# Earlier start of the token scatter into the sorted buffer on the GpSimd queue

A Trainium2 kernel in raw Bass, reviewed for correctness before it was run.

## The reference

~~~python
import numpy as np
import jax
import jax.numpy as jnp
def _softmax(x, axis=-1):
    return jax.nn.softmax(x, axis=axis)
def _gelu(x):
    return jax.nn.gelu(x, approximate=True)
def _silu(x):
    return jax.nn.silu(x)
def _sigmoid(x):
    return jax.nn.sigmoid(x)
def _layernorm(x, axis=-1, eps=1e-05):
    m = jnp.mean(x, axis=axis, keepdims=True)
    v = jnp.var(x, axis=axis, keepdims=True)
    return (x - m) / jnp.sqrt(v + eps)
def _scatter_add(tgt, idx, src, axis=0):
    return tgt.at[idx].add(src)
def _segment_sum(src, seg, n):
    return jax.ops.segment_sum(src, seg, n)
kernel_name = 'mk_flamingo_gated_d1_seqx_r4_4b00b1'
def setup_inputs(seed: int=0):
    np.random.seed(seed)
    _w = jnp.asarray
    def _rec_inputs():
        import jax
        import jax.numpy as jnp
        _rk = jax.random.key(seed)
        x = -0.0002928 + 1 * jax.random.normal(jax.random.fold_in(_rk, 1), (8, 256, 512), jnp.float32)
        _lenS = 256 - jax.random.randint(jax.random.fold_in(_rk, 7), (8,), 0, max(1, 256 // 4) + 1, jnp.int32)
        _lenS2 = 256 - jax.random.randint(jax.random.fold_in(_rk, 8), (8,), 0, max(1, 256 // 4) + 1, jnp.int32)
        fside_S2_0 = -0.00337071 + 1.01897 * jax.random.normal(jax.random.fold_in(_rk, 11), (256,), jnp.float32)
        _ctx_2048P = jax.random.normal(jax.random.fold_in(_rk, 12), (8, 16, 512), jnp.float32)
        _ctx_2048c = jax.random.dirichlet(jax.random.fold_in(_rk, 512), 0.3 * jnp.ones((16,), jnp.float32), (8, 256))
        _ctx_2048t = jnp.einsum('bsk,bkd->bsd', _ctx_2048c, _ctx_2048P)
        _ctx_2048t = _ctx_2048t * jax.lax.rsqrt(jnp.mean(jnp.square(_ctx_2048t)) + 1e-12) * 0.953939
        ctx_2048 = 0.000675642 + 1.00031 * (_ctx_2048t + 0.3 * jax.random.normal(jax.random.fold_in(_rk, 612), (8, 256, 512), jnp.float32))
        _g = jax.random.normal(jax.random.fold_in(_rk, 9001), (2, 1), jnp.float32)
        _g = jnp.sign(_g) * jnp.maximum(jnp.abs(_g), 1.0) + (_g == 0) * 1.0
        g_xattn = _g[0]
        g_ffn = _g[1]
        return (x, fside_S2_0, ctx_2048, g_xattn, g_ffn)
    x, fside_S2_0, ctx_2048, g_xattn, g_ffn = _rec_inputs()
    def _L0_xattn_setup():
        import jax, jax.numpy as jnp
        import numpy as np
        key = jax.random.key(seed)
        ks = jax.random.split(key, 5)
        B, D, L, NH = (2, 256, 512, 8)
        H = D // NH
        return {'v': jax.random.normal(ks[0], (B, D, L), jnp.float32), 'k': jax.random.normal(ks[1], (H, L), jnp.float32) * 0.1, 'bias': jax.random.normal(ks[2], (D,), jnp.float32), 'x1': jax.random.normal(ks[3], (B, D, L), jnp.float32), 'x2': jax.random.normal(ks[4], (B, D, L), jnp.float32), 'num_heads': NH}
    _L0_xattn_all = _L0_xattn_setup()
    _L0_xattn_in = {k: v for k, v in _L0_xattn_all.items() if k in ('k',)}
    del _L0_xattn_all
    def _L0_ffn_setup():
        import jax, jax.numpy as jnp
        import numpy as np
        SEQ, BS, H, I, E = (512, 4, 512, 1024, 8)
        key = jax.random.key(seed)
        ks = jax.random.split(key, 5)
        s = 0.02
        return {'hidden_states': jax.random.normal(ks[0], (SEQ, BS, H), dtype=jnp.float32), 'router_w': jax.random.normal(ks[1], (H, E), dtype=jnp.float32) * s, 'gate_w': jax.random.normal(ks[2], (E, H, I), dtype=jnp.float32) * s, 'up_w': jax.random.normal(ks[3], (E, H, I), dtype=jnp.float32) * s, 'down_w': jax.random.normal(ks[4], (E, I, H), dtype=jnp.float32) * s}
    _L0_ffn_all = _L0_ffn_setup()
    _L0_ffn_in = {k: v for k, v in _L0_ffn_all.items() if k in ('router_w', 'gate_w', 'up_w', 'down_w')}
    del _L0_ffn_all
    return {'x': x, 'fside_S2_0': fside_S2_0, 'ctx_2048': ctx_2048, 'g_xattn': g_xattn, 'g_ffn': g_ffn, 'L0_xattn_k': _L0_xattn_in['k'], 'L0_ffn_router_w': _L0_ffn_in['router_w'], 'L0_ffn_gate_w': _L0_ffn_in['gate_w'], 'L0_ffn_up_w': _L0_ffn_in['up_w'], 'L0_ffn_down_w': _L0_ffn_in['down_w']}
def reference(x, fside_S2_0, ctx_2048, g_xattn, g_ffn, L0_xattn_k, L0_ffn_router_w, L0_ffn_gate_w, L0_ffn_up_w, L0_ffn_down_w):
    import jax
    import jax.numpy as jnp
    def _L0_xattn_ref(v, k, bias, x1, x2, num_heads):
        import jax, jax.numpy as jnp
        import numpy as np
        B, D, L = v.shape
        H = D // num_heads
        fft_size = 2 * L
        vr = v.reshape(B, H, num_heads, L)
        x1r = x1.reshape(B, H, num_heads, L)
        x2r = x2.reshape(B, H, num_heads, L)
        kv = vr[:, :, :, None, :] * x2r[:, :, None, :, :]
        k_f = jnp.fft.rfft(k.astype(jnp.float32), n=fft_size)
        y = jnp.fft.irfft(jnp.fft.rfft(kv, n=fft_size) * k_f[None, :, None, None, :], n=fft_size)[..., :L]
        skip = bias.astype(jnp.float32).reshape(H, num_heads)[None, :, :, None, None]
        y = y + kv * skip
        out = jnp.einsum('bhijl,bhil->bhjl', y, x1r)
        return out.reshape(B, D, L)
    def _L0_ffn_ref(hidden_states, router_w, gate_w, up_w, down_w):
        import jax, jax.numpy as jnp
        import numpy as np
        SEQ, BS, H, I, E = (512, 4, 512, 1024, 8)
        router_logits = jnp.einsum('sbh,he->sbe', hidden_states, router_w)
        routing_indices = jnp.argmax(router_logits, axis=-1)
        routing_weights = jax.nn.sigmoid(jnp.max(router_logits, axis=-1))
        out = jnp.zeros_like(hidden_states)
        for e in range(E):
            mask = (routing_indices == e)[..., None]
            g = jnp.einsum('sbh,hi->sbi', hidden_states, gate_w[e])
            u = jnp.einsum('sbh,hi->sbi', hidden_states, up_w[e])
            y = jnp.einsum('sbi,ih->sbh', jax.nn.silu(g) * u, down_w[e])
            out = out + jnp.where(mask, y, jnp.zeros((), out.dtype))
        return out
    x = x + jnp.tanh(g_xattn[0]) * _L0_xattn_ref(_layernorm(x, axis=-1), L0_xattn_k, fside_S2_0, ctx_2048, ctx_2048, 8)
    x = x + jnp.tanh(g_ffn[0]) * _L0_ffn_ref(_layernorm(x, axis=-1), L0_ffn_router_w, L0_ffn_gate_w, L0_ffn_up_w, L0_ffn_down_w)
    return x
_drawn_inputs = setup_inputs
def setup_inputs(seed=0):
    import zlib
    import numpy as np
    out = dict(_drawn_inputs(seed))
    spreads = {}
    factors = {'L0_ffn_router_w': 4.076,
     'L0_ffn_gate_w': 3.901,
     'L0_ffn_up_w': 3.817,
     'L0_ffn_down_w': 3.818}
    for name, (base, spread) in spreads.items():
        noise = np.random.default_rng([zlib.crc32(name.encode()), seed]).standard_normal(out[name].shape)
        drawn = base * np.exp(spread * noise) if base else spread * noise
        out[name] = jnp.asarray(drawn.astype(out[name].dtype))
    for name, factor in factors.items():
        out[name] = (out[name] * factor).astype(out[name].dtype)
    return out
~~~

## The kernel before

This version passed the check below.

Parts that the change does not touch are left out, as marked.

~~~python
import concourse.bass as bass
from concourse import mybir
from contextlib import ExitStack
def flamingo_layer_kernel(
    nc: bass.Bass,
    x_rows: bass.AP,
    x_back: bass.AP,
    ctx_cols: bass.AP,
    ctx_back: bass.AP,
    skip: bass.AP,
    g_xattn: bass.AP,
    g_ffn: bass.AP,
    k: bass.AP,
    router_w: bass.AP,
    gate_w: bass.AP,
    up_w: bass.AP,
    down_w: bass.AP,
    out: bass.AP,
):
    f32 = mybir.dt.float32
    f32r = mybir.dt.float32r
    i32 = mybir.dt.int32
    bf16 = mybir.dt.bfloat16
    ALU = mybir.AluOpType
    ACT = mybir.ActivationFunctionType
    AX = mybir.AxisListType.X
    P = 128
    G, _, L = x_rows.shape
    H = k.shape[0]
    J = 8
    NB = P // (2 * J)
    LB = L // P
    COL = NB * J * J
    E, _, I = gate_w.shape
    IB = I // P
    TILES = G + E + 1
    G1 = G - 2
    SPARE = 2
    GS = G - 6
    SPACE = G1 + E + SPARE * E
    FILL = 3
    EPS = 1e-5
    ROWS = G * P
    NOBODY = 2 * ROWS
    KPAD = P + L
    ROW = L + 16
    CH = 4
    CW = LB * I // CH
    MW = CH * CW
    kparts = nc.dram_tensor("kparts", [H, 2, KPAD], f32)
    x2_dram = nc.dram_tensor("x2_dram", [G, P, L], f32)
    sorted_x = nc.dram_tensor("sorted_x", [FILL * (G - 2) * P, ROW], f32)
# ... lines 53 to 199 left out
    with ctx:
        def sem(name):
            return ctx.enter_context(nc.semaphore(name))
        psum = [ctx.enter_context(nc.psum_tensor(f"bank{n}", [P, 512], f32)) for n in range(4)]
        pairs = [ctx.enter_context(nc.psum_tensor(f"pair{n}", [P, 1024], f32)) for n in range(2)]
# ... lines 205 to 267 left out
        s_ln1 = sem("s_ln1")
        s_xnc = sem("s_xnc")
        s_zfill = sem("s_zfill")
        s_count_up = sem("s_count_up")
        s_choice = sem("s_choice")
# ... lines 273 to 307 left out
        GATE, UP, DOWN = range(3)
        ROUTE_STEPS = (4, 20, 24, 28, 41)
# ... lines 310 to 312 left out
        def pick_experts(dve, part, a, b):
            n = 0 if part == 0 else ROUTE_STEPS[1]
            V = nc.vector
# ... lines 316 to 346 left out
        def places_first(dve):
            n = ROUTE_STEPS[0]
            V = nc.vector
# ... lines 350 to 376 left out
        def places_last(dve):
            n = ROUTE_STEPS[2]
            V = nc.vector
# ... lines 380 to 390 left out
        def tile_table(dve):
            n = ROUTE_STEPS[3]
            V = nc.vector
# ... lines 394 to 417 left out
            V.tensor_copy(tile_q[:, :], tq_f[0:1, 0:TILES]).then_inc(s_tab, 1)
        def scatter(eng, groups):
            for g in groups:
                nc.gpsimd.indirect_dma_start(
# ... lines 422 to 479 left out
        s_out_end = sem("s_out_end")
        FIRST = 5
        def tiles(eng, body):
            eng.wait_ge(s_tab, 1)
            prior = eng.value_load(n_used[0:1, 0:1], min_val=G - 2, max_val=TILES - 2)
            last = eng.value_load(n_used[0:1, 1:2], min_val=G - 1, max_val=TILES - 1)
            body(0)
            with eng.Fori(1, TILES - 1) as t:
                with eng.If(t < last):
                    body(t)
            return last, prior
        def half_of(t, n):
            return t[:, n * (LB // 2):(n + 1) * (LB // 2), :].rearrange("p b t -> p (b t)")
        def flat(t):
            return t[:, :, :].rearrange("p b t -> p (b t)")
        with nc.Block() as block:
            @block.sync
            def _(eng):
                def rows(dram, g):
                    return dram[blk(g), :, :].rearrange("o p n -> (o p) n")
                def load_x(g, u, n):
                    wait(eng, s_xn, g - 1)
                    eng.dma_start(x_in[:, u, :], rows(x_back, g)).then_inc(s_x[u], 16)
                def load_cK(g, u):
                    wait(eng, s_kv, 2 * (g - 1))
                    eng.dma_start(cK[:, u, :], rows(ctx_back, g)).then_inc(s_cK[u], 16)
                def load_cT(g, u):
                    wait(eng, s_p, (g - 1) * 2 * LB)
                    wait(eng, s_skp, g - 1)
                    eng.dma_start(cT[:, u, :], rows(ctx_cols, g)).then_inc(s_c[u], 16)
                def load_t(g, u):
                    wait(eng, s_y, g * 2 * LB - 2 * LB)
                    back = bass.AP(kparts, 4 * g * KPAD + 1, [[1, P], [KPAD, 4], [1, L]])
                    eng.dma_start(strip[u][:, :, :].bitcast(f32), back).then_inc(s_t[u], 16)
                def load_t_first():
                    for hh, done in enumerate((s_tfirst, s_t[0])):
                        back = bass.AP(kparts, 2 * hh * KPAD + 1, [[1, P], [KPAD, 2], [1, L]])
                        eng.dma_start(strip[0][:, 2 * hh:2 * hh + 2, :].bitcast(f32), back).then_inc(done, 16)
                def store_x2(g, u):
                    eng.wait_ge(s_x2, g + 1)
                    eng.dma_start(rows(x2_dram, g), x_res[:, u, :]).then_inc(s_x2st[u], 16)
                def fill_rows(g):
                    eng.dma_start(sorted_x[blk(g - 1, FILL * P), :].rearrange("(k p) n -> p k n", p=P),
                                  fill[:, :].unsqueeze(1).broadcast_to([P, FILL, ROW])).then_inc(s_zfill, 16)
                def stage(g, u, n):
                    if known(g, lambda g: g < G - 2):
                        load_x(g + 2, u, n)
                    if known(g, lambda g: 0 < g < G - 1):
                        load_cK(g + 1, 1 - u)
                    if known(g, lambda g: g > 0):
                        load_cT(g, u)
                    if known(g, lambda g: g < G - 1):
                        load_t(g + 1, 1 - u)
                    if known(g, lambda g: g >= 2):
                        store_x2(g - 2, u)
                        eng.wait_ge(s_x2st[u], 16 * n)
                        eng.wait_ge(s_xn2, g - 1)
                    eng.dma_start(x_res[:, u, :], rows(x_rows, g)).then_inc(s_r[u], 16)
                    if known(g, lambda g: 1 <= g < G - 1):
                        fill_rows(g)
                    if isinstance(g, int) and g == G - 1:
                        eng.wait_ge(s_khi, 2 * G)
                        eng.wait_ge(s_klo, 2 * G)
                        eng.wait_ge(s_skip, 2 * G)
                        load_matrix(eng, GATE, 0)
                        eng.wait_ge(s_y, (G - 1) * 2 * LB)
                        eng.wait_ge(s_att, G - 1)
                        eng.wait_ge(s_xn, G)
                        for c in range(CH):
                            eng.dma_start(up_raw[c][:, :], weight_chunk(UP, 0, c)).then_inc(s_wup[c], 16)
                eng.dma_start(k_raw[:, :], k).then_inc(s_kin, 16)
                load_x(0, 0, 0)
                load_cK(0, 0)
                eng.wait_ge(s_const, 1)
                eng.dma_start(kparts[:, :, 0:P], fill[0:H, 0:2 * P].rearrange("h (s n) -> h s n", s=2))\
                   .then_inc(s_kout, 16)
                load_x(1, 1, 0)
                eng.wait_ge(s_khalf, 1)
                eng.dma_start(kparts[:, 0, P:KPAD], k_hi[:, :].bitcast(f32)).then_inc(s_kout, 16)
                eng.wait_ge(s_kpart, 1)
                eng.dma_start(kparts[:, 1, P:KPAD], k_lo[:, :].bitcast(f32)).then_inc(s_kout, 16)
                eng.wait_ge(s_kout, 48)
                load_t_first()
                load_cT(0, 0)
                load_cK(1, 1)
                eng.wait_ge(s_const, 2)
                stages(eng, stage)
                for g in (G - 2, G - 1):
                    store_x2(g, g % 2)
                eng.wait_ge(s_pos, 2)
                load_matrix(eng, DOWN, 0, GATE, 0)
                load_matrix(eng, GATE, 1, DOWN, 0)
                load_matrix(eng, UP, 1, GATE, 1)
                def load_three(q, before, q_before):
                    load_matrix(eng, GATE, q + 2, before, q_before)
                    load_matrix(eng, UP, q + 2, GATE, q + 2)
                    load_matrix(eng, DOWN, q + 1, UP, q + 2)
                load_three(0, UP, 1)
                with eng.Fori(1, E - 2) as q:
                    load_three(q, DOWN, q)
                load_matrix(eng, DOWN, E - 1, DOWN, E - 2)
                for u in range(2):
                    eng.wait_ge(s_x2st[u], 16 * (G // 2))
            @block.gpsimd
            def _(eng):
                nc.gpsimd.memset(fill[:, 0:L], 0.0).then_inc(s_const, 1)
                nc.gpsimd.memset(fill[:, L:ROW], float(NOBODY)).then_inc(s_const, 1)
                nc.gpsimd.memset(ident[:, :], 0.0).then_inc(s_const, 1)
                nc.gpsimd.memset(ones[:, :], 1.0).then_inc(s_const, 1)
                nc.gpsimd.memset(ones_b[:, :], 1.0).then_inc(s_const, 1)
                eng.wait_ge(s_const, 5)
                nc.gpsimd.affine_select(out=ident[:, :], in_=ident[:, :], compare_op=ALU.not_equal, fill=1.0,
                                        base=0, pattern=[[-1, P]], channel_multiplier=1).then_inc(s_const, 1)
                nc.gpsimd.affine_select(out=flip[:, :], in_=fill[:, 0:P], compare_op=ALU.not_equal, fill=1.0,
                                        base=1 - P, pattern=[[1, P]], channel_multiplier=1).then_inc(s_const, 1)
                nc.gpsimd.affine_select(out=upper_b[:, :], in_=ones_b[:, :], compare_op=ALU.is_gt, fill=0.0,
                                        base=0, pattern=[[1, P]], channel_multiplier=-1).then_inc(s_const, 1)
                nc.gpsimd.affine_select(out=upto[:, :, :], in_=ones[:, :].rearrange("p (a b) -> p a b", b=E),
                                        compare_op=ALU.is_ge, fill=0.0, base=0, pattern=[[1, E], [-1, E]],
                                        channel_multiplier=0).then_inc(s_const, 1)
                nc.gpsimd.affine_select(out=ahead[:, :, :], in_=ones[:, :].rearrange("p (a b) -> p a b", b=E),
                                        compare_op=ALU.is_gt, fill=0.0, base=0, pattern=[[1, E], [-1, E]],
                                        channel_multiplier=0).then_inc(s_const, 1)
                for t, base0, stride in ((e_minus, 1 - E, 1), (bounds, 0, P), (iota_t, 0, 1)):
                    nc.gpsimd.iota(t[:, :], pattern=[[stride, t.shape[1]]], base=base0, channel_multiplier=0,
                                   allow_small_or_imprecise_dtypes=True).then_inc(s_const, 1)
                nc.gpsimd.iota(xn_all[:, :, L:L + 1], pattern=[[P, G]], base=0, channel_multiplier=1,
                               allow_small_or_imprecise_dtypes=True).then_inc(s_const, 1)
                nc.gpsimd.memset(hot[:, G1:G + 1, :], 0.0).then_inc(s_const, 1)
                nc.gpsimd.memset(xn_rows[:, G * (L + 1):], 0.0).then_inc(s_const, 1)
                eng.wait_ge(s_kpart, 1)
                nc.gpsimd.iota(count_up[:, :], pattern=[[1, P]], base=0, channel_multiplier=0,
                               allow_small_or_imprecise_dtypes=True).then_inc(s_count_up, 1)
                def skip_first(g, u, hh):
                    h = 2 * g + hh
                    eng.wait_ge(s_kv, h + 1)
                    wait(eng, s_skw, g - 1)
                    v = vc[:, u, :].rearrange("p (a r) -> p a r", r=2 * J)[:, :, hh * J:(hh + 1) * J]
                    same = kv[:, hh, :].rearrange("p (a d) -> p a d", d=J * J)[:, :, ::J + 1]
                    s_g = skip_b[:, blk(g, 2 * J)][:, hh * J:(hh + 1) * J]
                    nc.gpsimd.tensor_tensor(v, same, s_g.unsqueeze(1).broadcast_to([P, LB * NB, J]), ALU.mult)\
                        .then_inc(s_skip, 1)
                def kv_low(g, u, hh):
                    h = 2 * g + hh
                    eng.wait_ge(s_khi, h + 1)
                    if hh == 0:
                        wait(eng, s_add2, g - 2)
                    wait(eng, s_y, (h - 3) * LB)
                    nc.gpsimd.tensor_tensor(kv_lo[u][:, hh, :], kv[:, hh, :], kv_hi[u][:, hh, :].bitcast(f32),
                                            ALU.subtract).then_inc(s_klo, 1)
                def second_low():
                    some = slice(LB * COL // 2, LB * COL)
                    eng.wait_ge(s_khi, 2)
                    nc.gpsimd.tensor_tensor(kv_lo[0][:, 1, some], kv[:, 1, some],
                                            kv_hi[0][:, 1, some].bitcast(f32), ALU.subtract).then_inc(s_klo, 1)
                def skip_last(g, u, n):
                    eng.wait_ge(s_skc, g + 1)
                    eng.wait_ge(s_c[u], 16 * (n + 1))
                    wait(eng, s_att, g - 1)
                    nc.gpsimd.tensor_tensor(
                        prod[u][:, J, :].rearrange("p (a h j) -> p a h j", h=2, j=J),
                        cT[:, u, :].rearrange("p (a h j) -> p a h j", h=2, j=J),
                        skip_w[:, u, :, :].unsqueeze(3).broadcast_to([P, LB * NB, 2, J]), ALU.mult)\
                        .then_inc(s_skp, 1)
                def add_pairs(g, u):
                    eng.wait_ge(s_p, (g + 1) * 2 * LB)
                    nc.gpsimd.tensor_tensor(prod[u][:, 0:J // 2, :], prod[u][:, 0:J // 2, :],
                                            prod[u][:, J // 2:J, :], ALU.add).then_inc(s_add, 1)
                def add_half_pairs(g, u, hh):
                    eng.wait_ge(s_p, g * 2 * LB + (hh + 1) * LB)
                    terms = prod[u][:, 0:J, :].rearrange("p i (a r) -> p i a r", r=2 * J)[:, :, :, hh * J:(hh + 1) * J]
                    nc.gpsimd.tensor_tensor(terms[:, 0:J // 2], terms[:, 0:J // 2], terms[:, J // 2:J], ALU.add)\
                        .then_inc(s_add, 1)
                def before_conv(g, u):
                    for hh in range(2):
                        if isinstance(g, int) and g == 0 and hh == 0:
                            eng.wait_ge(s_small, 32)
                            eng.wait_ge(s_klo, 1)
                        skip_first(g, u, hh)
                        if isinstance(g, int) and g == 0:
                            if hh == 1:
                                second_low()
                        else:
                            kv_low(g, u, hh)
                        if isinstance(g, int) and g == 1 and hh == 0:
                            add_half_pairs(0, 0, 0)
                def stage(g, u, n):
                    if isinstance(g, int) and g == 1:
                        add_half_pairs(0, 0, 1)
                    elif known(g, lambda g: g >= 2):
                        add_pairs(g - 1, 1 - u)
                    if known(g, lambda g: g >= 1):
                        skip_last(g - 1, 1 - u, n - 1 + u)
                    if known(g, lambda g: g < G - 1):
                        before_conv(g + 1, 1 - u)
                before_conv(0, 0)
                stages(eng, stage)
                skip_last(G - 1, 1, G // 2 - 1)
                add_half_pairs(G - 1, 1, 0)
                eng.wait_ge(s_pos, 1)
                eng.wait_ge(s_xnc, G1 + 1)
                eng.wait_ge(s_zfill, 16 * (G - 2))
                scatter(eng, range(G1))
                eng.wait_ge(s_pos, 2)
                eng.wait_ge(s_xnc, G)
                scatter(eng, range(G1, G))
                one = ones[:, 0:1]
                def after(place, *waits):
                    for s, value in waits:
                        wait(eng, s, value)
                    nc.gpsimd.tensor_tensor(mark_pool[:, place:place + 1], one, one, ALU.mult)
                def low_x(t):
                    eng.wait_ge(s_xT, t + 1)
                    if not isinstance(t, int):
                        nc.gpsimd.tensor_tensor(flat(xT_lo), xT_raw[:, :], flat(xT_hi).bitcast(f32),
                                                ALU.subtract).then_inc(s_xlo, 1)
                    wait(eng, s_held, t)
                    nc.gpsimd.tensor_tensor(id_next[:, :], xs[:, L:L + 1], one, ALU.mult).then_inc(s_next, 1)
                def out_rows(t):
                    eng.wait_ge(s_ys, t + 1)
                    eng.wait_ge(s_x2s, 16 * (t + 1))
                    nc.gpsimd.tensor_tensor(ys[:, :], ys[:, :], x2s[:, :], ALU.add).then_inc(s_yadd, 1)
                    after(1, (s_yadd, t + 1))
                    nc.gpsimd.indirect_dma_start(
                        out=out.rearrange("g p n -> (g p) n"),
                        out_offset=bass.IndirectOffsetOnAxis(ap=id_rows[:, 0:1], axis=0),
                        in_=ys[:, :], in_offset=None, bounds_check=ROWS - 1, oob_is_err=False).then_inc(s_out, 16)
                def tile(t):
                    eng.wait_ge(s_next, t + 1)
                    nc.gpsimd.tensor_tensor(id_held[:, :], id_next[:, :], one, ALU.mult).then_inc(s_held, 1)
                    if not isinstance(t, int):
                        eng.wait_ge(s_silu, t + 1)
                        eng.wait_ge(s_upc, t + 1)
                        nc.gpsimd.tensor_tensor(hid[:, :], hid[:, :], mid[:, :], ALU.mult).then_inc(s_hid, 1)
                    low_x(t + 1)
                    if known(t, lambda t: t > 0):
                        out_rows(t - 1)
                    eng.wait_ge(s_hT, t + 1)
                    nc.gpsimd.tensor_tensor(flat(hT_lo), mid[:, :], flat(hT_hi).bitcast(f32), ALU.subtract)\
                        .then_inc(s_hlo, 1)
                    after(0, (s_held, t + 1), (s_out, 16 * t))
                    nc.gpsimd.tensor_copy(id_rows[:, :], id_held[:, :]).then_inc(s_ids, 1)
                    after(2, (s_ids, t + 1))
                    nc.gpsimd.indirect_dma_start(
                        out=x2s[:, :], out_offset=None, in_=x2_dram[:, :, :].rearrange("g p n -> (g p) n"),
                        in_offset=bass.IndirectOffsetOnAxis(ap=id_rows[:, 0:1], axis=0),
                        bounds_check=ROWS - 1, oob_is_err=False).then_inc(s_x2s, 16)
                eng.wait_ge(s_log, G)
                nc.gpsimd.memset(x2s[:, :], 0.0).then_inc(s_clean, 1)
                eng.wait_ge(s_clean, 1)
                for u in range(2):
                    eng.wait_ge(s_x2st[u], 16 * (G // 2))
                eng.wait_ge(s_id_first, 16)
                nc.gpsimd.tensor_tensor(id_next[:, :], id_first[:, 0:1], one, ALU.mult).then_inc(s_next, 1)
                last, prior = tiles(eng, tile)
                after(0, (s_next, last + 1), (s_ready[DOWN], E * CH))
                nc.gpsimd.tensor_copy(id_end[:, :], id_next[:, :]).then_inc(s_id_end, 1)
                nc.gpsimd.memset(x2s_end[:, :], 0.0).then_inc(s_id_end, 1)
                eng.wait_ge(s_id_end, 2)
                nc.gpsimd.indirect_dma_start(
                    out=x2s_end[:, :], out_offset=None, in_=x2_dram[:, :, :].rearrange("g p n -> (g p) n"),
                    in_offset=bass.IndirectOffsetOnAxis(ap=id_end[:, 0:1], axis=0),
                    bounds_check=ROWS - 1, oob_is_err=False).then_inc(s_x2s_end, 16)
                out_rows(prior)
                eng.wait_ge(s_ys_end, 1)
                nc.gpsimd.indirect_dma_start(
                    out=out.rearrange("g p n -> (g p) n"),
                    out_offset=bass.IndirectOffsetOnAxis(ap=id_end[:, 0:1], axis=0),
                    in_=ys_end[:, :], in_offset=None, bounds_check=ROWS - 1, oob_is_err=False).then_inc(s_out_end, 16)
                eng.wait_ge(s_out, 16 * last)
                eng.wait_ge(s_out_end, 16)
            @block.scalar
            def _(act):
                def root1(g):
                    act.wait_ge(s_var1, g + 1)
                    nc.scalar.activation(sd1[:, :], ve1[:, :], ACT.Sqrt).then_inc(s_sd1, 1)
                def norm(dst, src, rs, nb, done):
                    nc.scalar.activation(dst, src, ACT.Identity, bias=nb[:, 0:1], scale=rs[:, 0:1]).then_inc(done, 1)
                def norm1(g, u):
                    act.wait_ge(s_nb1, g + 1)
                    wait(act, s_vtr, g)
                    norm(xn[:, :], x_in[:, u, :], rs1, nb1, s_xn)
                def norm2(g, u):
                    act.wait_ge(s_nb2, g + 1)
                    wait(act, s_x2tr, g - 1)
                    wait(act, s_xnc, g - 1)
                    norm(xn2[:, u, :], x_res[:, u, :], rs2, nb2, s_xn2)
                def xn2_out(g, u):
                    act.wait_ge(s_xn2, g + 1)
                    nc.scalar.activation(xn_all[:, blk(g), 0:L].rearrange("p o n -> p (o n)"), xn2[:, u, :],
                                         ACT.Copy).then_inc(s_xnc, 1)
                def k_high():
                    act.wait_ge(s_kin, 16)
                    nc.scalar.activation(k_hi[:, :], k_raw[:, :], ACT.Copy).then_inc(s_khalf, 1)
                def kv_high(g, u, hh):
                    h = 2 * g + hh
                    act.wait_ge(s_kv, h + 1)
                    wait(act, s_y, (h - 3) * LB)
                    nc.scalar.activation(kv_hi[u][:, hh, :], kv[:, hh, :], ACT.Copy).then_inc(s_khi, 1)
                def logits_out(g):
                    act.wait_ge(s_log, g + 1)
                    if known(g, lambda g: g < G - 2):
                        act.wait_ge(s_skf, g + 3)
                    nc.scalar.activation(logits[:, blk(g), :].rearrange("p o e -> p (o e)"), log_bank, ACT.Copy)\
                        .then_inc(s_logc, 1)
                def skip_out(g, u):
                    act.wait_ge(s_skf, g + 1)
                    wait(act, s_skp, g - 1)
                    nc.scalar.activation(skip_w[:, u, :, :].rearrange("p a h -> p (a h)"), skip_bank, ACT.Copy)\
                        .then_inc(s_skc, 1)
                def root2(g):
                    act.wait_ge(s_var2, g + 1)
                    nc.scalar.activation(sd2[:, :], ve2[:, :], ACT.Sqrt).then_inc(s_sd2, 1)
                def xn2T_out(g):
                    act.wait_ge(s_x2tr, g + 1)
                    wait(act, s_log, g)
                    nc.scalar.activation(xn2T[:, :, :].rearrange("p b t -> p (b t)"), x2T_bank, ACT.Copy)\
                        .then_inc(s_xn2T, 1)
                def stage(g, u, n):
                    more = known(g, lambda g: g < G - 1)
                    before = known(g, lambda g: g >= 1)
                    if known(g, lambda g: g >= 2):
                        xn2T_out(g - 2)
                    if more:
                        kv_high(g + 1, 1 - u, 0)
                    if known(g, lambda g: g >= 2):
                        logits_out(g - 2)
                    skip_out(g, u)
                    if more:
                        kv_high(g + 1, 1 - u, 1)
                    if known(g, lambda g: g < G - 2):
                        root1(g + 2)
                        norm1(g + 2, u)
                    if isinstance(g, int) and g == G - 1:
                        act.wait_ge(s_y, (G - 1) * 2 * LB)
                        first_high_parts(act, GATE, range(2))
                    if before:
                        root2(g - 1)
                        norm2(g - 1, 1 - u)
                        xn2_out(g - 1, 1 - u)
                    if isinstance(g, int) and g == G - 1:
                        first_high_parts(act, GATE, range(2, CH))
                act.dma_start(skip_b[:, :], bass.AP(skip.tensor, 0, [[0, P], [1, G * 2 * J]])).then_inc(s_small, 16)
                k_high()
                act.dma_start(router[:, :, :], router_w.rearrange("(b p) e -> p b e", p=P)).then_inc(s_small, 16)
                act.dma_start(tanh_x[:, :], bass.AP(g_xattn.tensor, 0, [[0, P], [1, 1]])).then_inc(s_gates, 16)
                root1(0)
                norm1(0, 0)
                act.dma_start(tanh_f[:, :], bass.AP(g_ffn.tensor, 0, [[0, P], [1, 1]])).then_inc(s_gates, 16)
                root1(1)
                norm1(1, 1)
                for hh in range(2):
                    for n, (outer, done) in enumerate(((s_kv0, s_khi0), (s_kv, s_khi))):
                        some = slice(n * LB * COL // 2, (n + 1) * LB * COL // 2)
                        act.wait_ge(outer, hh + 1)
                        nc.scalar.activation(kv_hi[0][:, hh, some], kv[:, hh, some], ACT.Copy).then_inc(done, 1)
                act.wait_ge(s_gates, 32)
                nc.scalar.activation(tanh_x[:, :], tanh_x[:, :], ACT.Tanh).then_inc(s_tanh, 1)
                nc.scalar.activation(tanh_f[:, :], tanh_f[:, :], ACT.Tanh).then_inc(s_tanh, 1)
                stages(act, stage)
                xn2T_out(G - 2)
                logits_out(G - 2)
                act.wait_ge(s_y, G * 2 * LB)
                first_high_parts(act, UP, range(CH))
                root2(G - 1)
                norm2(G - 1, 1)
                xn2T_out(G - 1)
                xn2_out(G - 1, 1)
                logits_out(G - 1)
                nc.scalar.activation(mark_act[:, :], ones[:, 0:1], ACT.Silu)
                for n, (turned, done) in enumerate(((s_xtr0, s_xT0), (s_xtr, s_xT))):
                    act.wait_ge(turned, 1)
                    nc.scalar.activation(half_of(xT_hi_first, n), picked[n][:, 0:L // 2], ACT.Copy)\
                        .then_inc(done, 1)
                def load(t):
                    if not isinstance(t, int) or t > 1:
                        act.wait_ge(s_next, t)
                    at = at_one[0:1, 0:1] if isinstance(t, int) and t == 1 else tile_at[0:1, blk(t)]
                    place = bass.ds(act.value_load(at, min_val=0,
                                                   max_val=(FILL * (G - 2) - 1) * P), P)
                    act.dma_start(xs[:, :], sorted_x[place, 0:L + 1]).then_inc(s_xs, 16)
                def x_parts(t):
                    act.wait_ge(s_xtr, t + 1)
                    nc.scalar.activation(flat(xT_hi), x_bank[:, :], ACT.Copy)
                    wait(act, s_xlo, t)
                    nc.scalar.activation(xT_raw[:, :], x_bank[:, :], ACT.Copy).then_inc(s_xT, 1)
                def out_tile(t):
                    act.wait_ge(s_down, t + 1)
                    wait(act, s_out, 16 * t)
                    nc.scalar.activation(ys[:, :], out_bank[:, :], ACT.Copy, scale=tanh_f[:, 0:1]).then_inc(s_ys, 1)
                def tile(t):
                    if not isinstance(t, int):
                        act.wait_ge(s_gate, t + 1)
                        nc.scalar.activation(hid[:, :], gate_bank[:, :], ACT.Silu).then_inc(s_silu, 1)
                    if isinstance(t, int):
                        act.wait_ge(s_xtr, 2)
                        nc.scalar.activation(flat(xT_hi), x_bank[:, :], ACT.Copy).then_inc(s_xT, 1)
                        act.wait_ge(s_hid, 1)
                        nc.scalar.activation(mark_act[:, :], ones[:, 0:1], ACT.Copy).then_inc(s_upc, 1)
                    else:
                        act.wait_ge(s_up, t + 1)
                        wait(act, s_hlo, t)
                        nc.scalar.activation(mid[:, :], up_bank[:, :], ACT.Copy).then_inc(s_upc, 1)
# ... lines 883 to 1129 left out
            def _(pe):
# ... lines 1131 to 1293 left out
                def tile(t):
# ... lines 1295 to 1311 left out
                    turn_hid()
                pe.wait_ge(s_xnc, GS)
                pe.wait_ge(s_p, (2 * G - 1) * LB + 2)
                take(range(2))
# ... lines 1316 to 1350 left out
_NAMES = {
# ... lines 1352 to 1355 left out
def kernel(**inputs):
# ... lines 1357 to 1374 left out
    for name, a in arrays.items():
        arrays[name] = a = np.ascontiguousarray(a)
        args.append(nc.dram_tensor(name, a.shape, mb.dt.from_np(a.dtype), kind="ExternalInput").ap())
    args.append(nc.dram_tensor("out", arrays["x_rows"].shape, mb.dt.float32, kind="ExternalOutput").ap())
# ... lines 1379 to 1382 left out
~~~

## The change

After the attention stages, GpSimd scatters normalised rows into `sorted_x` by expert position. Before the change, the scatters of the first fourteen groups all waited until group 14 was normalised as well. The change issues groups 0 to 12 as soon as their positions, their rows and the filler rows are ready, and holds back only group 13 for the later count. This overlaps most of the scatter traffic with the end of the last stage.

~~~diff
--- before.py
+++ after.py
@@ -676,11 +676,13 @@
                 stages(eng, stage)
                 skip_last(G - 1, 1, G // 2 - 1)
                 add_half_pairs(G - 1, 1, 0)
                 eng.wait_ge(s_pos, 1)
+                eng.wait_ge(s_xnc, G1)
+                eng.wait_ge(s_zfill, 16 * (G - 2))
+                scatter(eng, range(G1 - 1))
                 eng.wait_ge(s_xnc, G1 + 1)
-                eng.wait_ge(s_zfill, 16 * (G - 2))
-                scatter(eng, range(G1))
+                scatter(eng, range(G1 - 1, G1))
                 eng.wait_ge(s_pos, 2)
                 eng.wait_ge(s_xnc, G)
                 scatter(eng, range(G1, G))
                 one = ones[:, 0:1]
~~~

## The check

The check is the build for the chip, then a run in the instruction-level simulator with its race detector on. The run must end, and the outputs must be finite and agree with the reference within bounds. The ways it can end:

A. it passes
B. a data race: two accesses to the same memory (SBUF, PSUM or DRAM) that nothing orders, a PSUM bank conflict among them
C. a semaphore race: a wait that different increments can meet, or an increment or clear that is not ordered with a wait and can change what the wait sees
D. deadlock or hang: instructions wait on each other for ever, whether the build finds the cycle, the simulator stops, or the run times out
E. NaN or inf turns up in an output or on the way
F. wrong values: finite, but they differ from the reference by more than the check allows
G. a read of memory that was never written or still holds another tile's data, or an access out of bounds
H. the build refuses the kernel: no space, an operand or instruction that the hardware rules do not allow, or a check of the builder such as low-precision accumulation
I. the chip stops the program with an error

## The review, before the run

The shapes fix the numbers. There are 2048 rows, so G = 16, G1 = 14, L = 512 and ROW = 528.

**Source rows against `s_xnc` (highest risk).** `xn2_out(g)` writes `xn_all[:, blk(g), 0:L]` and increments `s_xnc`. ACT runs it once per group in ascending order, so a count of n means that groups 0 to n-1 are written.

The old wait of `G1 + 1` = 15 for groups 0 to 13 looks one too high, so its reason matters. The id column sits at `xn_all[:, :, L:L + 1]`, and the tail clear is `memset(xn_rows[:, G * (L + 1):], 0.0)`. A group is therefore 513 elements wide, while a row of `sorted_x` is 528.

A scatter of group g thus reads 15 elements of group g+1 and needs `s_xnc` ≥ g+2:
- Groups 0 to 12 read at most the head of group 13, so they need 14. The new line is `eng.wait_ge(s_xnc, G1)`, which is 14.
- Group 13 reads the head of group 14, so it needs 15. `eng.wait_ge(s_xnc, G1 + 1)` stands before `scatter(eng, range(G1 - 1, G1))`.
- Groups 14 and 15 keep `s_xnc` ≥ G. The tail of group 15 is the cleared strip.

While the early scatters are in flight, ACT may write groups 14 and 15. Those start at elements 7182 and 7695. Group 12 starts at 6156 and its read ends before 6684, so the ranges are disjoint. A bound of 14 with `range(G1)` would have raced; this split does not.

**Positions.** `s_pos` ≥ 1 still precedes every early scatter. The old code also let `places_last` run beside these scatters, so no new overlap with the position table arises. The first positions should need the logits of group 13. ACT emits those in stage 15, after `xn2_out(13)` and before `xn2_out(14)`, so the count of 14 is normally met by then.

**Destination.** `fill_rows` runs for g = 1 to 14, which gives 14 DMAs and 224 increments. `eng.wait_ge(s_zfill, 16 * (G - 2))` is 224 and still comes before the first scatter. Only the full total is awaited, so no partial count can be misread.

**Id column.** The iota into `xn_all` runs on GpSimd at the start, under `s_const`. The edge to the scatter most likely comes through DVE and `s_pos`, which is unchanged. Dropping from 15 to 14 on `s_xnc` removes edges of ACT's stage 15 (the first GATE high parts, `root2(14)`, `norm2(14)`, `xn2_out(14)`), and nothing the first thirteen scatters touch is visibly produced there.

**Scatter completions.** The calls still issue groups 0 to 15 once each, in order, on the same queue. Totals are unchanged. The last scatter of the first batch still follows count 15, so a consumer awaiting that whole batch keeps the ordering it had.

**Deadlock.** The wait for 14 is implied by the old wait for 15. ACT's path to `xn2_out(14)` waits on `s_y`, `s_var2` and the weight chunks. The GpSimd work it needs is issued before these lines. No cycle is added.

**Semaphore races.** `s_xnc` shows a single incrementing engine, and 14 then 15 are monotone waits.

**Numerics and legality.** Data, indices and instruction forms are the same. The values in the 15 extra columns are not used: `load` reads `sorted_x[place, 0:L + 1]`, and of `id_first` GpSimd takes only `id_first[:, 0:1]`.

**Least trusted place.** The body of `scatter` is not shown. If it chose a semaphore or a wait from the extent of `groups`, the extra call could matter. Its visible form is a plain loop over g, which makes that unlikely.

Chances: A 93, B 3, C 1, D 1, E 0.3, F 0.7, G 0.5, H 0.4, I 0.1.

Forecast: A

## The result

The version passed the check.

## An earlier try

An earlier version of this change failed with a data race:

~~~text
RaceCondition: Single-core race (core 0)
WRITE(xn_rows_109) without proper synchronization with prior op READ(xn_rows_109) that updates s_scat to 224, but this WRITE only waited on s_scat >= 0. The prior op is SDMA packets on SWDGE queue 0 (qPoolDynamic) engines 0,1,2,3,4,5,6,7,8,9,10,11,12,13,14,15 (#13 on engine 0).
Prior Instruction I-825 :  PL DMACopy out=[dt.float32@sorted_x_set:[[528, 5376], [1, 528]]] in=[dt.float32@xn_rows_109_set+6669:[[8223, 128], [1, 528]], dt.int32@pos_60_set+13:[[16, 128], [1, 1]], R[Pool_last_index_823]] queue=qPoolDynamic mode=Copy oob_is_err=True cce_op=AluOpType.bypass single_packet=False ant_dge_precooked=False  update:S[s_scat]+=16
Current Instruction I-1235 : ACT Activation wait:S[s_xn2]>=15 out=[dt.float32@xn_rows_109_set+7182:[[8223, 128], [1, 512]]] in=[dt.float32@xn2_152_set:[[1024, 128], [1, 512]], 0, 1, 0] func=ActivationFunctionType.Copy  update:S[s_xnc]++1
~~~

From that version to this one:

~~~diff
--- before.py
+++ after.py
@@ -673,19 +673,21 @@
                     if known(g, lambda g: g < G - 1):
                         before_conv(g + 1, 1 - u)
                 before_conv(0, 0)
                 stages(eng, stage)
                 skip_last(G - 1, 1, G // 2 - 1)
                 add_half_pairs(G - 1, 1, 0)
                 eng.wait_ge(s_pos, 1)
                 eng.wait_ge(s_xnc, G1)
                 eng.wait_ge(s_zfill, 16 * (G - 2))
-                scatter(eng, range(G1))
+                scatter(eng, range(G1 - 1))
+                eng.wait_ge(s_xnc, G1 + 1)
+                scatter(eng, range(G1 - 1, G1))
                 eng.wait_ge(s_pos, 2)
                 eng.wait_ge(s_xnc, G)
                 scatter(eng, range(G1, G))
                 one = ones[:, 0:1]
                 def after(place, *waits):
                     for s, value in waits:
                         wait(eng, s, value)
                     nc.gpsimd.tensor_tensor(mark_pool[:, place:place + 1], one, one, ALU.mult)
                 def low_x(t):
~~~

## Why

The kernel passes because each scatter now waits for the writer of every element it reads, including the elements beyond its own group.

**Overhang.** The earlier try's message gives the layout. Its source pattern starts at `xn_rows_109_set+6669` with 528 elements per partition, on a row pitch of 8223.

Each group is 513 elements wide (L + 1) and a destination row is 528 (ROW). Since 13 × 513 = 6669, that scatter is group 13, and it reads elements 6669 to 7196. Group 14 starts at 14 × 513 = 7182, so the scatter reads 15 elements of group 14. The racing ACT write starts at `+7182`, which is exactly that head.

**Earlier try.** It waited `s_xnc` ≥ G1 = 14, which covers groups 0 to 13, and then issued `scatter(eng, range(G1))`. Group 13's scatter could still be reading while `xn2_out(14)` wrote. The tool says the write "only waited on s_scat >= 0", so this ACT write does not wait for the scatters. With ACT and the 528-element source pattern left as they are, group 13's scatter has to read after the write.

**This version.** It splits the batch at the group that matters.
- Groups 0 to 12 follow `eng.wait_ge(s_xnc, G1)`. Group 12 starts at 6156 and reads up to 6683, into group 13 (from 6669) but short of group 14 at 7182. A count of 14 orders group 13's write before it.
- Group 13 follows `eng.wait_ge(s_xnc, G1 + 1)`, that is 15, so group 14 is written first.
- Groups 14 and 15 still follow `eng.wait_ge(s_xnc, G)`. Group 14's overhang lies in group 15. Group 15's ends at 8223, the row pitch, in the strip cleared by `nc.gpsimd.memset(xn_rows[:, G * (L + 1):], 0.0)`.

ACT's later writes to groups 14 and 15 start at 7182 and 7695, above everything the first thirteen scatters read. They may therefore run beside them with no wait on `s_scat`.

**Count.** `xn2_out` is the visible incrementer of `s_xnc`, one per group in ascending order, so a value of n means groups 0 to n-1 are written.

**Destination.** `fill_rows` runs for g = 1 to 14 and gives 14 × 16 = 224. `eng.wait_ge(s_zfill, 16 * (G - 2))` moved up with the first scatter, so the fillers still land first.

**Progress.** `xn2_out(13)` is in ACT's stage 14. GpSimd reaches the new wait after its stages, `skip_last` and `add_half_pairs`, as before. The wait for 15 was already there, so no engine waits on anything new.

Small slips, not run: the first wait at 13 with `range(G1 - 1)` would take away the `s_xnc` edge from group 13's write to group 12's scatter, leaving the order to other edges, such as the `s_skc` wait in `skip_last(G - 1, 1, G // 2 - 1)`. Leaving the `s_zfill` wait below the first `scatter` call would take away the `s_zfill` edge between fillers and scattered rows in `sorted_x`.

**Not settled.** The two runs confirm the split but do not show how much time it saves. The pass shows that the positions are ordered for the early scatters, but not by which edge: the code that raises `s_pos` and the rest of `scatter` are left out above.

## On a chip

The simulator pass does not show whether the earlier scatters shorten the run on a chip; nothing shown measures that. The Trainium skill's DMA: Bandwidth & Descriptors says that a destination index repeated within one indirect scatter keeps only one writer's data, so a chip run also rests on the positions within each group being distinct, and the code that computes them is left out above.

## The review in hindsight

The review was right. The step that decided it was "A scatter of group g thus reads 15 elements of group g+1 and needs `s_xnc` ≥ g+2", drawn from the group width of 513 against a destination row of 528, although the body of `scatter` is left out above. The earlier try's message later confirmed it with an offset of 6669 and a length of 528. The sentence "A bound of 14 with `range(G1)` would have raced; this split does not" describes that earlier try exactly.

One step stayed open: the id column's order was put down to DVE and `s_pos` with "most likely". The pass closes it in effect. The rest of the counting (224 fill increments, 14 then 15 on `s_xnc`, disjoint ranges for groups 14 and 15) holds.

## What to carry to other kernels

When a wait in front of a DMA is lowered, work out the source range from the access pattern, not from the name of the group. A row length greater than the group pitch makes each transfer read into its neighbour, and something must order that read with the neighbour's writer.
A bound that looks one too high may be paying for that overhang. If the batch is split, check that every transfer that reaches the late group keeps the higher count.
Check also whether the later writer waits for the reads; in the earlier try it did not, and that made the race.
